# A change to a kernel

A Trainium2 kernel in raw Bass. Each change is traced through the code before it is run; then its result is given, and at the end why.

## The inputs

From the reference program:

~~~python
kernel_name = 'mk_xattn_ffn_d2_seqx_r8_412e62'
~~~

The reference program's inputs, by name, type and shape:

~~~text
x: float32 [8, 128, 256]
ctx_2048: float32 [8, 128, 256]
L0_xattn_encoding: float32 [2, 1, 1, 256, 8]
L0_xattn_Wq: float32 [128, 128]
L0_xattn_bq: float32 [128]
L0_xattn_Wk: float32 [128, 128]
L0_xattn_bk: float32 [128]
L0_xattn_Wv: float32 [128, 128]
L0_xattn_bv: float32 [128]
L0_xattn_Wm: float32 [128, 128]
L0_xattn_bm: float32 [128]
L0_ffn_router_weight: float32 [16, 256]
L0_ffn_e_bias: float32 [16]
L0_ffn_w_up: float32 [16, 256, 128]
L0_ffn_w_down: float32 [16, 128, 256]
L0_ffn_shared_up: float32 [256, 512]
L0_ffn_shared_down: float32 [512, 256]
L1_xattn_Wq: float32 [256, 256]
L1_xattn_Wk: float32 [256, 256]
L1_xattn_Wv: float32 [256, 256]
L1_ffn_W: float32 [256, 256]
L1_ffn_bias: float32 [256]
L1_ffn_rw1: float32 [64, 256]
L1_ffn_rb1: float32 [64]
L1_ffn_rw2: float32 [32, 64]
L1_ffn_rb2: float32 [32]
L1_ffn_A: float32 [16, 16, 256]
L1_ffn_B: float32 [16, 256, 16]
L1_ffn_gates: float32 [16]
~~~

## The kernel

This version passes the check below. Parts that the changes do not touch are left out, as marked.

~~~python
from contextlib import ExitStack
import numpy as np
import concourse.bass as bass
from concourse import mybir
F32 = mybir.dt.float32
BF16 = mybir.dt.bfloat16
I32 = mybir.dt.int32
ALU = mybir.AluOpType
ACT = mybir.ActivationFunctionType
AX_X = mybir.AxisListType.X
P = 128
NB = 8
D = 256
HD = 8
LN_EPS = 1e-5
RMS_EPS = 1e-6
SCALE = HD ** -0.5
# ... lines 18 to 20 left out
VROW = 40
QUADS = 4
# ... lines 23 to 34 left out
TILES = 2 * TOK // P + NE - 1
TILE_PAIRS = (TILES + 1) // 2
IN_DEPTH = 6
OUT_DEPTH = 4
CTX_PAIRS = NB // 2
class Steps:
    def __init__(self, eng, sem):
        self.eng, self.sem, self.base, self.n = eng, sem, 0, 0
    def then(self, ins):
        self.n += 1
        ins.then_inc(self.sem, 1)
        self.eng.wait_ge(self.sem, self.base + self.n)
# ... lines 47 to 51 left out
def build(nc, t, out):
    with ExitStack() as ctx:
        def sb(name, shape, dt=F32):
            return ctx.enter_context(nc.sbuf_tensor(name, shape, dt))
        def sem(name):
            return ctx.enter_context(nc.semaphore(name))
        psum = ctx.enter_context(nc.psum_tensor("psum", [P, 8, 512], F32))
# ... lines 59 to 64 left out
        ctx_all = sb("ctx_all", [P, NB, D])
# ... lines 66 to 85 left out
        vt = [sb(f"vt{i}", [P, 2, 16, VROW]) for i in range(2)]
# ... lines 87 to 104 left out
        before = sb("before", [P, P], BF16)
        ones16 = sb("ones16", [P, P], BF16)
        page_no = sb("page_no", [P, TILES, NE])
        earlier = sb("earlier", [P, 4, 4])
        beats = sb("beats", [P, 2, NB, 4, 4])
        zero_row = sb("zero_row", [P, D])
        pages = sb("pages", [P, 2, NE], I32)
        page_end = sb("page_end", [P, NE + 1])
        picked = sb("picked", [P, 2, NB, NE])
        slot_f = sb("slot_f", [P, 2 * NB])
        slots = sb("slots", [P, 2 * NB], I32)
        weight = sb("weight", [P, 2, NB])
        owner = sb("owner", [P, 2, TILES])
        inv_var = sb("inv_var", [P, NB])
        owner_i = sb("owner_i", [P, TILES], I32)
        hot_t = sb("hot_t", [P, NB, NE])
        top = [sb(f"top{i}", [P, NB]) for i in range(2)]
        top_i = sb("top_i", [P, NB])
        comb = sb("comb", [P, NB, NE])
# ... lines 124 to 129 stand in the diff
        ss = sb("ss", [P, 64])
        rs = sb("rs", [P, 64])
        qkn = sb("qkn", [P, 2, D])
        wd = sb("wd", [P, 2, 2 * D])
        wb = sb("wb", [P, 2, D])
        w1 = sb("w1", [P, 2, RH])
        w2 = sb("w2", [2 * RH, 2, NE])
        nrb1 = sb("nrb1", [2 * RH, 2])
        eh = sb("eh", [2 * RH, HALF // 2])
        zh = sb("zh", [2 * RH, HALF // 2])
        wxa = [sb(f"wxa{i}", [P, D]) for i in range(4)]
        wxaT = [sb(f"wxaT{i}", [P, 2, P]) for i in range(2)]
        scr = nc.dram_tensor("stack_scratch", (SETS, 2, P * 8, D), BF16, kind="Internal").ap()
        keys = nc.dram_tensor("key_scratch", (NB, P * 8, D), BF16, kind="Internal").ap()
        sorted_x = nc.dram_tensor("sorted_x", (TILES * P, D), F32, kind="Internal").ap()
        sorted_y = nc.dram_tensor("sorted_y", (TILES * P, D), F32, kind="Internal").ap()
        x_in = [sem(f"x_in{i}") for i in range(2)]
        w_in = sem("w_in")
# ... lines 148 to 152 left out
        misc_full = sem("misc_full")
# ... lines 154 to 156 left out
        pv_done = sem("pv_done")
# ... lines 158 to 208 left out
        k_rest = sem("k_rest")
# ... lines 210 to 212 left out
        k_fill = sem("k_fill")
        t_full = sem("t_full")
        t_done = sem("t_done")
        u_full = sem("u_full")
        w_done = sem("w_done")
        r_done = sem("r_done")
        s_done = sem("s_done")
        d_full = sem("d_full")
        y_out = sem("y_out")
        y_stored = [sem(f"y_stored{i}") for i in range(OUT_DEPTH)]
        gathered = [sem(f"gathered{i}") for i in range(NB)]
        xt_full = sem("xt_full")
        xt_free = sem("xt_free")
        wm_full = sem("wm_full")
        lg_full = sem("lg_full")
        lg_taken = sem("lg_taken")
        hot_ready = sem("hot_ready")
        rank_full = sem("rank_full")
# ... lines 231 to 237 stand in the diff
        roots_done = sem("roots_done")
        dve_step = sem("dve_step")
        pool_step = sem("pool_step")
        def misc(u):
            return psum[:, 4 + u % 3, :]
        def exp_buf(k):
            return psum[:, 2 * (k % 2):2 * (k % 2) + 2, :]
        def pv_bank(i):
            return psum[:, 6 + i, :]
        def ffn_x(b):
            return (qstk if b < NB // 2 else kstk)[2][:].rearrange("p k n -> p (k n)").bitcast(F32)[
                :, (b % 4) * D:(b % 4 + 1) * D]
        def f32_of(stack):
            return stack[:].rearrange("p k n -> p (k n)").bitcast(F32)
        def tile_x(n):
            k = n % IN_DEPTH
            return prob[k // 2][:, (k % 2) * 2 * D:(k % 2 + 1) * 2 * D]
        def tile_xT(n):
# ... lines 256 to 307 left out
        for use_ in PROLOGUE:
            PRO_AT[use_] = N_PRO
            N_PRO += banks_of(use_)
        A_AT, A_END = {}, N_PRO
        for b_ in range(NB):
            for spot_ in range(2 * PAIRS):
                for use_ in a_uses(b_, spot_):
                    A_AT[use_] = A_END
                    A_END += banks_of(use_)
        def first_use(start, uses, steps, flags, b):
            if isinstance(b, int):
                return start + sum(count(uses, steps, flags, x) for x in range(b))
            per = count(uses, steps, flags, 1)
            return start + count(uses, steps, flags, 0) - per + per * b
        CHUNK = NCH // 4
        FFN_IN = 16 * (2 * 4 + 2)
        B_EARLY = 6
        N_SHARED = NCH - NE
# ... lines 326 to 340 stand in the diff
            return 5 if use[0] in ("q", "dh", "dlg") or use in (("dxT", 1), ("dxT", 3), ("dxT", 5), ("dxT", 7)) else 4
        C_USES = (C_PRO + [(use_, home(use_)) for b_ in range(NB) for use_ in C_SLOTS[b_].values()]
                  + [(use_, home(use_)) for use_ in D_ORDER])
        C_ORDER = [use_ for use_, _ in C_USES]
        def c_bank(use):
            return psum[:, C_USES[C_ORDER.index(use)][1], :]
        def until(kinds, use):
            return len([x for x in C_ORDER[0:C_ORDER.index(use) + 1] if x[0] in kinds])
# ... lines 349 to 357 stand in the diff
        def wait_bank(eng, use):
            n = C_ORDER.index(use)
            for earlier_, bank_ in C_USES[0:n][::-1]:
# ... lines 361 to 366 stand in the diff
            return c_bank(use)[:, 0:D].rearrange("p (f n) -> p f n", f=2)
        def xt_bank(b):
            return psum[:, 4 + b % 2, :]
        wm_bank, lg_bank, rank_bank = psum[:, 6, 0:D], psum[:, 7, 0:NB * NE], psum[:, 6, 0:P + NE]
        def y_banks(y):
            return psum[:, 2:4, :] if y % 2 == 0 else psum[:, 4:6, :]
        def stack_rows(par, ten, half):
            return scr[par, ten].rearrange("(k r) n -> r k n", r=P)[:, 4 * half:4 * half + 4, :]
        def parts_count(b):
            return 96 * (b // SETS + 1) + 16 * (b % SETS == 0)
        def ones_of(eng, par):
            halves = vt[par][:].rearrange("m a (g t j) r -> m (a g) t j r", g=2, t=2)
            eng.memset(halves[:, :, 0, :, 24:25], 1.0)
            eng.memset(halves[:, :, 1, :, 17:18], 1.0).then_inc(pv_free, 1)
        def add_factors(eng):
            eng.tensor_tensor(qk[:], rope_ab[:, 0], rope_ab[:, 1], ALU.add).then_inc(qk_ready, 1)
        def take_rest(eng, par):
            eng.tensor_tensor(qk_rest[:], qk[:], parts[par][:, :, 0, :], ALU.subtract).then_inc(rest_done, 1)
        def take_third(eng, par, tens=slice(0, 2)):
            eng.tensor_tensor(parts[par][:, tens, 2, :], qk_rest[:, tens, :], parts[par][:, tens, 1, :], ALU.subtract
# ... lines 387 to 389 left out
        def _(sp):
# ... lines 391 to 397 left out
            sp.dma_start(ctx_all[:, 1, :], t["ctx"][1]).then_inc(ctx_in[1], 16)
# ... lines 399 to 475 left out
            for dst, name in ((wc[:], "wc"), (wd[:], "wd"), (wb[:], "wb"), (w1[:], "w1"), (w2[:], "w2"),
# ... lines 477 to 483 left out
            def keys_c_from_dram(b):
                sp.wait_ge(k_out[b], 48)
                if b >= SETS:
                    sp.wait_ge(st_full, NB * PAIRS + (b - SETS + 1) * C_STEPS)
# ... lines 488 to 513 left out
            sp.wait_ge(k_scaled, CTX_PAIRS)
# ... lines 515 to 517 left out
            for n in range(TILE_PAIRS):
                if n + IN_DEPTH < TILE_PAIRS:
# ... lines 520 to 524 left out
            for r in range(OUT_DEPTH):
                sp.wait_ge(y_stored[r], 16 * times_of(r, TILE_PAIRS, OUT_DEPTH))
# ... lines 527 to 552 left out
        def _(pe):
            def project(b, w, bank):
                src = xn[b % 2][:] if w == 0 else ctx_all[:, b, :]
# ... lines 556 to 558 left out
                last.then_inc(misc_full, 1)
            def values(b, bank):
                for mb in range(2):
                    last = nc.tensor.matmul(bank[:, mb * P:(mb + 1) * P], ctx_all[:, b, mb * P:(mb + 1) * P],
                                            wa[:, 4, :], start=True, stop=True)
                return last
            def max_scores(par, pair, u):
                for s in range(2):
# ... lines 567 to 573 left out
                    last.then_inc(misc_full, 1)
            def max_transpose(half, bank):
# ... lines 576 to 579 left out
                last.then_inc(misc_full, 1)
# ... lines 581 to 592 left out
            def pv(b, t):
# ... lines 594 to 598 left out
                for mb in range(2):
                    for j in range(4):
                        k, s = 2 * t + j // 2, j % 2
                        last = nc.tensor.matmul(
                            pv_bank(1)[32 * j:32 * j + 32, g * D:(g + 1) * D],
                            vt[b % 2][:, mb, 4 * t + j, 8:40] if low else vt[b % 2][:, mb, 4 * t + j, 0:32],
                            prob[(b * PAIRS + k) % 3][:, (2 * s + mb) * D:(2 * s + mb + 1) * D],
                            start=(low and mb == 0), stop=(not low and mb == 1), skip_group_check=True)
                last.then_inc(pv_done, 1)
# ... lines 608 to 619 left out
            nc.tensor.matmul(misc(0)[:, 0:1], wa[:, 5, :], cols[:, 4:5], start=True, stop=True).then_inc(misc_full, 1)
            for use in PROLOGUE[1:]:
                kind, b = use[0:2]
                u = PRO_AT[use]
                if u > 2 and kind != "max":
                    pe.wait_ge(misc_free, u - 2)
                if kind == "q":
                    pe.wait_ge(xn_ready, b + 1)
                    project(b, 0, misc(u))
                elif kind == "k":
                    pe.wait_ge(ctx_in[b], 16)
                    project(b, 2, misc(u))
                elif kind == "v":
                    values(0, misc(u)).then_inc(misc_full, 1)
                elif kind == "maxT":
# ... lines 635 to 642 left out
            def a_use(use, bank, u):
                kind, b = use[0:2]
                if kind != "max":
                    pe.wait_ge(misc_free, u - 2)
                if kind == "max":
# ... lines 648 to 650 left out
                elif kind == "q":
                    pe.wait_ge(xn_ready, b + 1)
                    project(b, 0, bank)
                elif kind == "k":
                    pe.wait_ge(ctx_rest, 16)
                    project(b, 2, bank)
                elif kind == "maxT":
                    pe.wait_ge(neg_done, 2 * b + use[2] + 1)
                    max_transpose(use[2], bank)
                else:
# ... lines 661 to 665 left out
                    last.then_inc(misc_full, 1)
            for b in range(NB):
                for spot in range(2 * PAIRS):
# ... lines 669 to 671 left out
                    elif spot % 2:
                        pass
                    elif step < PAIRS - 1:
                        scores(b, step + 1)
                    elif b + 1 < NB:
# ... lines 677 to 681 left out
            def transposes(blocks, bank):
                for n, blk in enumerate(blocks):
                    last = nc.tensor.transpose(bank[:, n * P:(n + 1) * P], blk, eye[:])
                last.then_inc(misc_full, 1)
            def up(c, g):
# ... lines 687 to 692 left out
                for f in range(2):
                    last = nc.tensor.matmul(psum[:, n % 2, :], wup[:, f, NE + g, :],
                                            xnT[:, f, c * HALF:(c + 1) * HALF], start=(f == 0), stop=(f == 1))
                last.then_inc(h_full, 1)
            def down(c, g):
                n = c * N_SHARED + g
                pe.wait_ge(a_done, n + 1)
                if n == 0:
                    pe.wait_ge(k_raw, CTX_PAIRS)
# ... lines 702 to 728 left out
            def turn_context(p):
# ... lines 730 to 733 left out
                for n in range(4):
                    last = nc.tensor.transpose(psum[:, 4 + p % 2, n * P:(n + 1) * P],
                                               ctx_all[:, 2 * p + n // 2, (n % 2) * P:(n % 2 + 1) * P], eye[:])
                last.then_inc(cT_full, 1)
            def project_keys(p):
                pe.wait_ge(cT_free, p + 1)
                for t_ in range(2):
                    for f in range(2):
                        last = nc.tensor.matmul(psum[:, p, t_ * D:(t_ + 1) * D],
                                                ctx_all[:, 2 * p + t_, f * P:(f + 1) * P], wc[:, f, D:2 * D],
                                                start=(f == 0), stop=(f == 1))
                last.then_inc(k_full, 1)
            def turn_keys(p):
                pe.wait_ge(k_scaled, p + 1)
                if p >= 2:
                    pe.wait_ge(k_rest, p - 1)
                else:
                    pe.wait_ge(y_free, 2)
                for n in range(4):
                    last = nc.tensor.transpose(psum[:, 4 + p % 2, n * P:(n + 1) * P], k_flat(p)[:, n * P:(n + 1) * P],
# ... lines 754 to 776 left out
            up(0, 0)
            up(0, 1)
            for n in range(2 * N_SHARED):
                down(n // N_SHARED, n % N_SHARED)
                if n + 2 < 2 * N_SHARED:
                    up((n + 2) // N_SHARED, (n + 2) % N_SHARED)
            def turn_rows(blocks, bank):
                for n, blk in enumerate(blocks):
                    last = nc.tensor.transpose(bank[:, n * P:(n + 1) * P], blk, eye[:])
                last.then_inc(misc_full, 1)
            def halves_of(buf):
                return [buf[:, f * P:(f + 1) * P] for f in range(2)]
            def project_queries(g, t_):
                for f in range(2):
                    last = nc.tensor.matmul(c_bank(("q", g))[:, t_ * D:(t_ + 1) * D], xT1[:, t_, f, :], wc[:, f, 0:D],
                                            start=(f == 0), stop=(f == 1))
                return last
            def c_use(use, done=0):
                kind, n = use
# ... lines 796 to 807 stand in the diff
                    wait_freed(pe, ("xT", n))
                    for t_ in range(done, len(GROUPS[n])):
                        last = project_queries(n, t_)
                    last.then_inc(misc_full, 1)
                elif kind == "qT":
                    wait_freed(pe, ("q", n))
                    turn_rows([x for t_ in range(len(GROUPS[n])) for x in halves_of(qkn[:, t_])], bank)
                elif kind == "o":
                    pe.wait_ge(o3_ready, NB + n + 1)
                    turn_rows(halves_of(o3), bank)
                elif kind == "dxT":
                    pe.wait_ge(xn_ready, 3 * NB + n + 1)
                    turn_rows(halves_of(xn[n % 2]), bank)
                elif kind == "dh":
                    wait_freed(pe, ("dxT", 4 * n + 3))
                    for s in range(2):
                        cols_of = slice(n * HALF + s * D, n * HALF + s * D + D)
                        for f in range(2):
                            last = nc.tensor.matmul(bank[RH * s:RH * s + RH, 0:D], w1[:, f, :], xnT[:, f, cols_of],
                                                    start=(f == 0), stop=(f == 1))
                    last.then_inc(misc_full, 1)
                else:
                    wait_freed(pe, ("dh", n))
                    for j in range(4):
                        last = nc.tensor.matmul(bank[:, j * NE:(j + 1) * NE], eh[:, (j % 2) * P:(j % 2 + 1) * P],
                                                w2[:, j // 2, :], start=True, stop=True)
                    last.then_inc(misc_full, 1)
            def scores_c(b, par, k, first=False):
                if not first:
                    pe.wait_ge(exp_done, NB * PAIRS + b * C_STEPS + k)
                if k % 2 == 0:
                    pe.wait_ge(stack_c[par][k // 2], 32 * (b // SETS + 1))
                for pp in range(2):
                    for ch in range(2):
                        for s in range(2):
                            at, rows = 2 * pp + ch, slice(ROWS * s, ROWS * s + ROWS)
                            last = nc.tensor.matmul(exp_buf(k)[:, s, at * P:(at + 1) * P],
                                                    kstk[par][rows, 2 * k + pp, ch * P:(ch + 1) * P],
                                                    qstk[par][rows, 2 * k + pp, ch * P:(ch + 1) * P],
                                                    start=True, stop=True)
                last.then_inc(st_full, 1)
            def pv_c(b, par, k):
# ... lines 850 to 856 stand in the diff
                        h = 4 * pp + j
                        at = 4 * (j % 2) + 2 * pp + j // 2
                        last = nc.tensor.matmul(pv_bank(b % 2)[32 * j:32 * j + 32, k * P:(k + 1) * P],
                                                v[:, 8 * k + h, 0:32] if pp else v[:, 8 * k + h, 8:40],
                                                prob[k % 2][:, at * P:(at + 1) * P],
                                                start=(pp == 0), stop=(pp == 1), skip_group_check=True)
                last.then_inc(pv_done, 1)
            def turn(n):
                pe.wait_ge(tile_in[n % IN_DEPTH], 16 * times_of(n % IN_DEPTH, n + 1, IN_DEPTH))
                if n >= 2:
                    pe.wait_ge(t_done, n - 1)
                for t_ in range(len(tiles_of(n))):
                    for f in range(2):
                        last = nc.tensor.transpose(psum[:, 6 + n % 2, (2 * t_ + f) * P:(2 * t_ + f + 1) * P],
                                                   tile_x(n)[:, (2 * t_ + f) * P:(2 * t_ + f + 1) * P], eye[:])
                last.then_inc(t_full, 1)
            def tile_up(n):
                pe.wait_ge(t_done, n + 1)
# ... lines 875 to 877 left out
                for t_ in range(len(tiles_of(n))):
                    for f in range(2):
                        last = nc.tensor.matmul(psum[:, n % 2, t_ * P:(t_ + 1) * P],
# ... lines 881 to 884 left out
            def tile_down(n, experts):
# ... lines 886 to 888 left out
                for t_, tile in enumerate(tiles_of(n)):
                    w = wdn[:, bass.ds(experts[tile], 1), :].rearrange("p o d -> p (o d)")
                    last = nc.tensor.matmul(psum[:, 2 + n % 2, t_ * D:(t_ + 1) * D],
                                            act2[n % 2][:, t_ * P:(t_ + 1) * P], w, start=True, stop=True)
                last.then_inc(d_full, 1)
            pe.wait_ge(lg_taken, 1)
            pe.wait_ge(slots_ready, 1)
            turn(0)
            turn(1)
            pe.wait_ge(owner_ready, 1)
            experts = owners_on(mybir.EngineType.PE)
            tile_up(0)
            pe.wait_ge(y_free, 1)
            for n in range(TILE_PAIRS):
                if n + 2 < TILE_PAIRS:
                    turn(n + 2)
                if n + 1 < TILE_PAIRS:
                    tile_up(n + 1)
                tile_down(n, experts)
# ... lines 908 to 915 stand in the diff
                    wait_freed(pe, ("xT", 2))
                    project_queries(2, 0)
                c_use(use, done=int(use == ("q", 2)))
            wait_freed(pe, ("qT", 1))
            scores_c(0, 0, 0)
            def slot_c(b):
                for spot in range(2 * C_STEPS):
                    step = spot // 2
                    if spot % 2:
                        pv_c(b, b % 2, step)
                    elif step < C_STEPS - 1:
                        scores_c(b, b % SETS, step + 1)
                    elif b + 1 < NB:
                        scores_c(b + 1, (b + 1) % SETS, 0)
                    if spot in C_SLOTS[b]:
                        c_use(C_SLOTS[b][spot])
            for b in range(NB):
                slot_c(b)
            def wide(b):
                if b >= 4:
                    pe.wait_ge(result, b - 3)
                for f in range(2):
                    last = nc.tensor.matmul(psum[:, b % 4, :], xnT[:, f, b * P:(b + 1) * P], wd[:, f, :],
                                            start=(f == 0), stop=(f == 1))
                last.then_inc(wide_done, 1)
            def flip_wxa(b):
# ... lines 942 to 944 left out
                for f in range(2):
                    last = nc.tensor.transpose(psum[:, 6 + b % 2, f * P:(f + 1) * P], wxa[b % 4][:, f * P:(f + 1) * P],
                                               eye[:])
                last.then_inc(wt_full, 1)
            def delta(b):
                pe.wait_ge(wt_done, b + 1)
                for f in range(2):
                    last = nc.tensor.matmul(psum[:, b % 4, 0:D], wxaT[b % 2][:, f, :], wb[:, f, :],
                                            start=False, stop=(f == 1), skip_group_check=True)
                last.then_inc(delta_done, 1)
            pe.wait_ge(exp_done, NB * (PAIRS + C_STEPS) + 1)
            wide(0)
            c_use(("dxT", 4))
            c_use(("dxT", 5))
            c_use(("o", 7))
            wide(1)
            c_use(("dxT", 6))
            wide(2)
            c_use(("dxT", 7))
            wide(3)
            c_use(("dh", 1))
# ... lines 966 to 969 left out
            c_use(("dlg", 1))
# ... lines 971 to 983 left out
        def _(act):
# ... lines 985 to 988 left out
            def first_parts(b):
# ... lines 990 to 992 left out
                nc.scalar.copy(parts[b % 2][:, :, 0, :], qk[:]).then_inc(hi_done, 1)
            def second_parts(b):
                act.wait_ge(rest_done, b + 1)
                nc.scalar.copy(parts[b % 2][:, :, 1, :], qk_rest[:]).then_inc(mid_done, 1)
            def take_values(b):
                u = A_AT["v+wm", b - 1]
                act.wait_ge(misc_full, u + 1)
                if b >= 2:
                    act.wait_ge(pv_done, QUADS * (b - 1))
                nc.scalar.copy(vt[b % 2][:, :, :, 8:16], misc(u)[:, 0:D].rearrange("m (a h d) -> m a h d", a=2, d=HD)
                               ).then_inc(v_taken, 1)
            act.dma_start(cols[:], t["cols"]).then_inc(w_in, 16)
            act.dma_start(ctx_all[:, 0, :], t["ctx"][0]).then_inc(ctx_in[0], 16)
            act.dma_start(eye[:], t["eye"]).then_inc(eye_in, 16)
            act.dma_start(eye16[:], t["eye16"]).then_inc(eye_in, 16)
            act.dma_start(ctx_all[:, 2, :], t["ctx"][2]).then_inc(ctx_in[2], 16)
# ... lines 1009 to 1023 left out
            act.dma_start(ctx_all[:, 3:NB, :], t["ctx"].rearrange("b p d -> p b d")[:, 3:NB, :]).then_inc(ctx_rest, 16)
# ... lines 1025 to 1040 left out
            def activate(c, g):
                n = c * N_SHARED + g
                act.wait_ge(h_full, n + 1)
                nc.scalar.activation(rel[n % 2][:], psum[:, n % 2, :], ACT.Relu).then_inc(relu_done, 1)
                act.wait_ge(relu_done, n + 1)
                nc.scalar.activation(act2[n % 2][:], rel[n % 2][:], ACT.Square).then_inc(a_done, 1)
            def take_x(b):
                act.wait_ge(xt_full, b + 1)
                nc.scalar.copy(xnT[:, :, b * P:(b + 1) * P], xt_bank(b)[:, 0:D].rearrange("p (f n) -> p f n", f=2)
# ... lines 1050 to 1054 left out
            def square_keys(p):
                act.wait_ge(k_full, p + 1)
                nc.scalar.activation(k_squares(p), psum[:, p, :], ACT.Square).then_inc(k_squared, 1)
                nc.scalar.copy(k_flat(p), psum[:, p, :]).then_inc(k_raw, 1)
            def keys_hi(p):
# ... lines 1060 to 1062 left out
                nc.scalar.copy(k_parts(p)[:, :, 0, :], psum[:, 4 + p % 2, :].rearrange("p (t n) -> p t n", t=2)
                               ).then_inc(k_hi, 1)
            def keys_mid(p):
                act.wait_ge(k_rest, p + 1)
                nc.scalar.copy(k_parts(p)[:, :, 1, :], qk_rest[:]).then_inc(k_mid, 1)
            def take_weights(n):
                if n >= 2:
                    act.wait_ge(u_full, n - 1)
                for t_, tile in enumerate(tiles_of(n)):
                    w = wup[:, :, bass.ds(experts[tile], 1), :].rearrange("p f o i -> p f (o i)")
                    last = nc.scalar.copy(tile_w(n, t_).rearrange("p (f i) -> p f i", f=2), w)
                last.then_inc(w_done, 1)
            for p in range(CTX_PAIRS):
                act.wait_ge(cT_full, p + 1)
                nc.scalar.copy(ctx_all[:, 2 * p:2 * p + 2, :].rearrange("p t n -> p (t n)"), psum[:, 4 + p % 2, :]
# ... lines 1078 to 1080 left out
            square_keys(CTX_PAIRS - 1)
# ... lines 1082 to 1088 left out
            for n in range(TILE_PAIRS):
                if 2 <= n + 1 < TILE_PAIRS:
# ... lines 1091 to 1093 left out
                nc.scalar.activation(rel[n % 2][:, 0:wide], psum[:, n % 2, 0:wide], ACT.Relu).then_inc(r_done, 1)
# ... lines 1095 to 1100 left out
            def squares(g):
                use, wide = ("q", g), D * len(GROUPS[g])
                wait_filled(act, use)
                if g >= 2:
                    wait_freed(act, ("q", g - 1))
                at = D * (g == 1)
                nc.scalar.activation(sq[:, at:at + wide], c_bank(use)[:, 0:wide], ACT.Square).then_inc(sq_done, 1)
            def first_parts_c(g):
                use, n = ("qT", g), len(GROUPS[g])
                wait_filled(act, use)
                if g < 2:
                    act.wait_ge(parts_out[g], parts_count(NB - 2 + g))
                else:
                    for b in GROUPS[g - 2]:
                        act.wait_ge(parts_c[b], 48)
                nc.scalar.copy(parts[g % 2][:, 0:n, 0, :], c_bank(use)[:, 0:n * D].rearrange("p (t n) -> p t n", t=n)
                               ).then_inc(hi_done, 1)
            def second_parts_c(g):
                n = len(GROUPS[g])
# ... lines 1120 to 1131 stand in the diff
                nc.scalar.copy(xT1[:, 0:n].rearrange("p t f n -> p (t f n)"), c_bank(use)[:, 0:n * D]
                               ).then_inc(x_copied, 1)
            def take_x_d(n):
                use = ("dxT", n)
                wait_filled(act, use)
                nc.scalar.copy(xnT[:, :, n * P:(n + 1) * P], turned_bank(use)).then_inc(x_copied, 1)
            def center(b):
                act.wait_ge(mean_ready, b - 3)
                nc.scalar.activation(xn[b % 2][:], xall[:, b, :], ACT.Identity, bias=nmean[:, b:b + 1]
                                     ).then_inc(xn_ready, 1)
            def silu_exp(c):
                use = ("dh", c)
                wait_filled(act, use)
                nc.scalar.activation(zh[:], c_bank(use)[:, 0:D], ACT.Identity, bias=nrb1[:, 0:1])
                nc.scalar.activation(eh[:], c_bank(use)[:, 0:D], ACT.Exp, bias=nrb1[:, 1:2], scale=-1.0
                                     ).then_inc(eh_done, 1)
# ... lines 1148 to 1154 stand in the diff
            squares(1)
            first_parts_c(0)
            second_parts_c(0)
            take_x_c(2)
            first_parts_c(1)
            second_parts_c(1)
            squares(2)
            def slot_c(b):
                for k in range(C_STEPS):
                    act.wait_ge(st_full, NB * PAIRS + b * C_STEPS + k + 1)
                    nc.scalar.activation(prob[k % 2][:], exp_buf(k).rearrange("p a n -> p (a n)"), ACT.Exp,
                                         scale=SCALE).then_inc(exp_done, 1)
                    if k == 0:
                        if b in (1, 3):
                            for x in GROUPS[3 + b // 3]:
                                center(x)
                        if b == 1:
# ... lines 1172 to 1182 stand in the diff
                        if b in (2, 4):
                            first_parts_c(3 + b // 4)
                        if b == 5:
                            take_x_d(0)
                            take_x_d(1)
                    if k == 3:
                        if b == 0:
                            first_parts_c(2)
                        if b in (1, 3):
                            squares(3 + b // 3)
                        if b in (2, 4):
                            second_parts_c(3 + b // 4)
                        if b == 5:
                            take_x_d(2)
                            take_x_d(3)
            for b in range(NB):
                slot_c(b)
            def take_wxa(b):
# ... lines 1201 to 1203 left out
                nc.scalar.copy(wxaT[b % 2][:], psum[:, 6 + b % 2, 0:D].rearrange("p (f n) -> p f n", f=2)
# ... lines 1205 to 1210 left out
            gap_exp(1)
# ... lines 1212 to 1214 left out
        def _(pool):
# ... lines 1216 to 1236 left out
            nc.gpsimd.memset(vt[1][:], 0.0).then_inc(init, 1)
# ... lines 1238 to 1243 left out
            def divide(b):
# ... lines 1245 to 1248 left out
                o = o2[:].rearrange("p (n g t d) -> p g n t d", g=2, t=2, d=HD)
                by = den[:].rearrange("p (g n t) -> p g n t", g=2, t=2)
                for g in range(2):
                    last = nc.gpsimd.tensor_tensor(
                        o[:, g], cells[:, g, :, 0:2 * HD].rearrange("p n (t d) -> p n t d", d=HD),
                        by[:, g].unsqueeze(3).broadcast_to((P, 8, 2, HD)), ALU.mult)
# ... lines 1255 to 1304 left out
            for p in range(CTX_PAIRS):
# ... lines 1306 to 1311 left out
            def normalize_d(n):
                if n in (0, 4):
                    pool.wait_ge(roots_done, 1 + n // 4)
                if n >= 2:
                    wait_filled(pool, ("dxT", n - 2))
                else:
                    wait_freed(pool, ("xT", 4))
                nc.gpsimd.tensor_scalar(xn[n % 2][:], xall[:, n, :], nmean[:, n:n + 1], rstd[:, n:n + 1],
                                        ALU.add, ALU.mult).then_inc(xn_ready, 1)
            for r in range(OUT_DEPTH):
                pool.wait_ge(y_stored[r], 16 * times_of(r, TILE_PAIRS, OUT_DEPTH))
            for b in range(6):
                gather(b)
            third_c(0)
            for b in (6, 7):
                gather(b)
            def add_experts(b):
                pool.wait_ge(gathered[b], 32)
                for k in range(2):
                    steps.then(nc.gpsimd.tensor_scalar(gather_buf(b, k), gather_buf(b, k), weight[:, k, b:b + 1], 1.0,
                                                       ALU.mult, ALU.mult))
# ... lines 1333 to 1348 stand in the diff
            steps = Steps(dve, dve_step)
            def rsqrt(o, var, scale, eps, n, work=None):
                v, a = work or (rs_v[:, 0:n], rs_a[:, 0:n])
                steps.then(nc.vector.tensor_scalar(v, var, scale * ROOT_GAIN ** 2,
                                                   eps if not isinstance(eps, float) else eps * ROOT_GAIN ** 2,
                                                   ALU.mult, ALU.add))
                steps.then(nc.vector.tensor_scalar(o.bitcast(I32), v.bitcast(I32), -0.5, float(RSQRT_GUESS),
                                                   ALU.mult, ALU.add))
                roots_rest(o, v, a)
            def roots(o, v, a):
                steps.then(nc.vector.tensor_scalar(o.bitcast(I32), v.bitcast(I32), -0.5, float(RSQRT_GUESS),
                                                   ALU.mult, ALU.add))
                roots_rest(o, v, a)
            def roots_rest(o, v, a):
                for gain in (1.0, STEP_GAIN):
                    steps.then(nc.vector.tensor_tensor(a, o, v, ALU.mult))
                    steps.then(nc.vector.tensor_tensor(a, a, o, ALU.mult))
                    steps.then(nc.vector.scalar_tensor_tensor(out=a, in0=a, scalar=-10 / 3 * gain, in1=a,
# ... lines 1367 to 1398 left out
            def take_values(par, bank):
                return nc.vector.tensor_copy(vt[par][:, :, :, 8:16],
                                             bank[:, 0:D].rearrange("m (a h d) -> m a h d", a=2, d=HD))
# ... lines 1402 to 1411 left out
            def flip(b):
                dve.wait_ge(pv_done, b * QUADS + QUADS)
                nc.vector.transpose(pvT[:], pv_bank(1)).then_inc(pv_free, 1)
                dve.wait_ge(pv_free, b + 3)
                nc.vector.reciprocal(den[:].rearrange("p (x t) -> p x t", t=2),
                                     pvT[:].rearrange("p (x r) -> p x r", r=32)[:, :, 2 * HD:2 * HD + 2]
# ... lines 1418 to 1421 left out
            steps.then(nc.vector.memset(vt[0][:], 0.0))
# ... lines 1423 to 1433 left out
            for use in PROLOGUE:
                kind, b = use[0:2]
                u = PRO_AT[use]
                dve.wait_ge(misc_full, u + 1)
                if kind == "cb":
                    nc.vector.tensor_scalar(cb[:], misc(u)[:, 0:1], cols[:, 5:6], None, ALU.add).then_inc(misc_free, 1)
                elif kind == "v":
                    take_values(0, misc(u)).then_inc(misc_free, 1)
                elif kind == "max":
                    row_max(use[2], 0, misc(u))
                    dve.wait_ge(misc_full, u + 2)
                    row_max(use[2], 1, misc(u + 1))
                elif kind == "maxT":
                    take_maxT(0, misc(u))
                else:
                    if b and kind == "k":
                        dve.wait_ge(qk_ready, b + 1)
                    factors(int(kind == "k"), misc(u))
                    if (kind, b) == ("q", 0):
# ... lines 1453 to 1462 left out
                    if (kind, b) == ("q", 1):
# ... lines 1464 to 1466 left out
            def a_use(use, bank, u):
                kind, b = use[0:2]
                dve.wait_ge(misc_full, u + 1)
                if kind == "max":
# ... lines 1471 to 1473 left out
                    dve.wait_ge(misc_full, u + 2)
                    row_max(use[2], 1, misc(u + 1))
                elif kind == "q":
                    dve.wait_ge(qk_ready, b + 1)
                    factors(0, bank)
                elif kind == "k":
                    factors(1, bank)
                elif kind == "maxT":
# ... lines 1482 to 1619 left out
            def take_turned(n):
                dve.wait_ge(t_full, n + 1)
                nc.vector.tensor_copy(used(tile_xT(n), n), used(psum[:, 6 + n % 2, :], n)).then_inc(t_done, 1)
            def take_tile_y(n):
# ... lines 1624 to 1626 left out
                nc.vector.tensor_copy(used(tile_y(n), n), used(psum[:, 2 + n % 2, :], n)).then_inc(y_out, 1)
# ... lines 1628 to 1636 left out
            def attend_norm(first, n, added=False):
                if added:
                    pass
                elif first < 4:
# ... lines 1641 to 1656 left out
            def heads(v):
                return v.rearrange("n (h d) -> n h d", d=HD)
# ... lines 1659 to 1662 left out
            def scale_keys(p):
                dve.wait_ge(k_raw, p + 1)
                nc.vector.tensor_tensor(heads(k_flat(p)), heads(k_flat(p)), rope_ab[:, 0, 0, 64 * p:64 * p + 64
                                        ].unsqueeze(2).broadcast_to((P, 64, HD)), ALU.mult).then_inc(k_scaled, 1)
            def rest_keys(p):
# ... lines 1668 to 1670 left out
                nc.vector.tensor_tensor(qk_rest[:], psum[:, 4 + p % 2, :].rearrange("p (t n) -> p t n", t=2),
                                        k_parts(p)[:, :, 0, :], ALU.subtract).then_inc(k_rest, 1)
            def root_queries(g):
# ... lines 1674 to 1678 left out
                for t_, b in enumerate(blocks):
                    last = nc.vector.tensor_scalar(rs_v[:, 32 * t_:32 * t_ + 32], ss[:, 32 * t_:32 * t_ + 32],
                                                   ROOT_GAIN ** 2 / HD, eps_v[:, b:b + 1], ALU.mult, ALU.add)
                steps.then(last)
                roots(rs[:, 0:n], rs_v[:, 0:n], rs_a[:, 0:n])
                nc.vector.tensor_tensor(heads(qkn[:].rearrange("n t c -> n (t c)")[:, 0:8 * n]), heads(c_bank(use)[:, 0:8 * n]),
                                        rs[:, 0:n].unsqueeze(2).broadcast_to((P, n, HD)), ALU.mult
                                        ).then_inc(misc_free, 1)
            def rest_queries(g):
                use, n = ("qT", g), len(GROUPS[g])
                dve.wait_ge(hi_done, NB + g + 1)
                dve.wait_ge(lo_done, NB + g)
                if g == 0:
                    dve.wait_ge(k_lo, CTX_PAIRS)
                nc.vector.tensor_tensor(qk_rest[:, 0:n, :], c_bank(use)[:, 0:n * D].rearrange("p (t n) -> p t n", t=n),
                                        parts[g % 2][:, 0:n, 0, :], ALU.subtract).then_inc(misc_free, 1)
            def add_attended(b):
                use = ("o", b)
                wait_filled(dve, use)
                nc.vector.tensor_tensor(rows_of(b), c_bank(use)[:, 0:D], rows_of(b), ALU.add).then_inc(misc_free, 1)
                wait_freed(dve, use)
                steps.then(bn_stats_of(b, 1))
            def divide_c(b):
                dve.wait_ge(pv_done, NB * QUADS + (b + 1) * C_STEPS)
# ... lines 1703 to 1705 left out
                steps.then(nc.vector.reciprocal(den[:].rearrange("p (x t) -> p x t", t=2),
                                                cells[:, :, 2 * HD:2 * HD + 2]))
                for i in range(2):
                    last = nc.vector.tensor_tensor(
                        o2[:, i * P:(i + 1) * P].rearrange("p (n g t d) -> p g n t d", n=4, t=2, d=HD),
                        cells[:, 8 * i:8 * i + 8, 0:2 * HD].rearrange("p (g n) (t d) -> p g n t d", g=2, d=HD),
                        den[:, 16 * i:16 * i + 16].rearrange("p (g n t) -> p g n t", g=2, t=2).unsqueeze(4
                            ).broadcast_to((P, 2, 4, 2, HD)), ALU.mult)
# ... lines 1714 to 1721 left out
            for p in range(CTX_PAIRS - 1):
                reduce_keys(p)
            steps.then(reduce_keys(CTX_PAIRS - 1))
            rsqrt(rope_ab[:, 0, 0, :], rope_ab[:, 0, 1, :], 1.0 / HD, RMS_EPS, D, (qk[:, 0, :], qk[:, 1, :]))
            for p in range(CTX_PAIRS):
                scale_keys(p)
            add_shared(0)
            for n in range(TILE_PAIRS + 2):
                if n < TILE_PAIRS:
# ... lines 1731 to 1755 left out
            def hidden(c):
                use = ("dh", c)
# ... lines 1758 to 1761 left out
            def picks_of(c):
                use = ("dlg", c)
# ... lines 1764 to 1767 left out
                nc.vector.tensor_tensor(lg, c_bank(use)[:, 0:4 * NE].rearrange("p (b e) -> p b e", e=NE), row[0], ALU.add
# ... lines 1769 to 1818 left out
            def weigh(b):
# ... lines 1820 to 1822 left out
                nc.vector.tensor_tensor(wxa[b % 4][:].rearrange("p (e r) -> p e r", e=NE),
                                        psum[:, b % 4, D:2 * D].rearrange("p (e r) -> p e r", e=NE),
# ... lines 1825 to 1827 left out
            def finish(b):
                dve.wait_ge(delta_done, b + 1)
                nc.vector.tensor_tensor(xall[:, b, :], psum[:, b % 4, 0:D], xall[:, b, :], ALU.add
# ... lines 1831 to 1833 left out
            wait_filled(dve, ("dxT", 5))
# ... lines 1835 to 1851 left out
def layouts(inp):
    a = {k: np.asarray(v) for k, v in inp.items()}
    half, p4, s, d = np.meshgrid(np.arange(2), np.arange(4), np.arange(2), np.arange(HD), indexing="ij")
# ... lines 1855 to 1857 left out
    k_, s_, d_ = np.meshgrid(np.arange(PAIRS), np.arange(2), np.arange(HD), indexing="ij")
    v0 = (16 * d_ + 8 * (k_ // 4) + 4 * s_ + k_ % 4).ravel()
    j_, g_, e_ = np.meshgrid(np.arange(4), np.arange(4), np.arange(HD), indexing="ij")
# ... lines 1861 to 1868 left out
    enc = a["L0_xattn_encoding"].reshape(2, D, HD)
# ... lines 1870 to 1879 left out
    ch, hf, pm, sm, dm = np.meshgrid(np.arange(2), np.arange(2), np.arange(4), np.arange(2), np.arange(HD), indexing="ij")
    hd = 16 * hf + 4 * (2 * ch + sm) + pm
    q1, kv1 = (HD * hd + dm).ravel(), (2 * (HD * hd + dm)).ravel()
    pr, cv, sv, dv = np.meshgrid(np.arange(PAIRS), np.arange(2), np.arange(2), np.arange(HD), indexing="ij")
    v1 = (2 * (HD * (16 * (pr // 4) + 4 * (2 * cv + sv) + pr % 4) + dv) + 1).ravel()
    wkv = np.concatenate([a["L1_xattn_Wk"], a["L1_xattn_Wv"]], axis=0)
    wc = blocks(np.concatenate([a["L1_xattn_Wq"][q1].T, wkv[kv1].T, wkv[v1].T], axis=1))
# ... lines 1887 to 1892 left out
    t = {"wr": blocks(a["L0_ffn_router_weight"].T), "rows": np.broadcast_to(row, (P, row.size)),
         "wup": np.concatenate([up, s_up], axis=2), "wdn": np.concatenate([dn, s_dn], axis=1),
         "wc": wc, "wd": blocks(np.concatenate([a["L1_ffn_W"].T, wA], axis=1)), "wb": blocks(wB),
# ... lines 1896 to 1899 left out
def kernel(**inputs):
# ... lines 1901 to 1904 left out
    t = {k[3:]: nc.dram_tensor(k, v.shape, mybir.dt.from_np(v.dtype), kind="ExternalInput").ap()
         for k, v in arrays.items()}
    out = nc.dram_tensor("out_0", (NB, P, D), F32, kind="ExternalOutput").ap()
    build(nc, t, out)
    return run_bass_kernel_spmd(nc, [arrays], core_ids=[0]).results[0]["out_0"]
~~~

## The check

Each version is built for the chip and then run in the instruction-level simulator with its race detector on. The run must end, and the outputs must be finite and agree with the reference within bounds. A version can fail by a data race, a semaphore race, a deadlock, NaN or inf, wrong values, a read of memory that it has not written, or a refusal by the build. The simulator fills memory that was never written with NaN and refuses most reads of bytes that still belong to an earlier tile. The race detector takes semaphore waits and drains, with what follows from them, as order. Queue order serves between TensorE's matmuls and transposes, except in the row-tile case below; on another engine it does not order a compute instruction's write after an earlier compute instruction's read, whatever the distance. It also counts as data races, when nothing orders them, two engines on one PSUM bank and 32-partition quadrant, reads included; two matmuls from different row tiles of one tiling mode into one bank and quadrant; and two Pool instructions in which different Q7 cores both read or both write the same 16 partitions, the cores being counted from each operand's start partition. A wait on an engine's compute instruction covers its earlier compute instructions. Most reads of SBUF or PSUM bytes last written under another tensor's name are refused, padding included.

## Change 1, to the kernel above

~~~diff
--- before.py
+++ after.py
@@ -124,6 +124,7 @@
         rel = [sb(f"rel{i}", [P, HALF]) for i in range(2)]
         act2 = [sb(f"act2{i}", [P, HALF]) for i in range(2)]
         wc = sb("wc", [P, 2, 3 * D])
+        v_flat = sb("v_flat", [P, NB - 2, D])
         eps_v = sb("eps_v", [P, NB])
         xT1 = sb("xT1", [P, 2, 2, P])
         sq = sb("sq", [P, 2 * D])
@@ -231,7 +232,9 @@
         k_raw = sem("k_raw")
         slots_ready = sem("slots_ready")
         weights_ready = sem("weights_ready")
+        v_full = sem("v_full")
         v_copied = sem("v_copied")
+        vt_filled = sem("vt_filled")
         x_copied = sem("x_copied")
         mean_ready = sem("mean_ready")
         experts_added = sem("experts_added")
@@ -326,15 +329,15 @@
         B_END = A_END
         C_STEPS = 4
         GROUPS = [(0,), (1,), (2, 3), (4, 5), (6, 7)]
-        C_PRO = [(("v", 0), 4), (("xT", 0), 6), (("q", 0), 5), (("xT", 1), 7), (("q", 1), 4), (("qT", 0), 0),
+        C_PRO = [(("xT", 0), 6), (("q", 0), 5), (("xT", 1), 7), (("q", 1), 4), (("qT", 0), 0),
                  (("xT", 2), 6), (("qT", 1), 1), (("q", 2), 5)]
-        C_SLOTS = {0: {0: ("v", 1), 5: ("qT", 2)},
-                   1: {0: ("v", 2), 2: ("xT", 3), 3: ("o", 0), 5: ("q", 3)},
-                   2: {0: ("v", 3), 3: ("qT", 3), 5: ("o", 1)},
-                   3: {0: ("v", 4), 2: ("xT", 4), 3: ("o", 2), 5: ("q", 4)},
-                   4: {0: ("v", 5), 3: ("qT", 4), 5: ("o", 3)},
-                   5: {0: ("v", 6), 2: ("dxT", 0), 3: ("dxT", 1), 4: ("o", 4), 5: ("dxT", 2), 6: ("dxT", 3), 7: ("dh", 0)},
-                   6: {0: ("v", 7), 4: ("o", 5), 5: ("dlg", 0)},
+        C_SLOTS = {0: {5: ("qT", 2)},
+                   1: {2: ("xT", 3), 3: ("o", 0), 5: ("q", 3)},
+                   2: {3: ("qT", 3), 5: ("o", 1)},
+                   3: {2: ("xT", 4), 3: ("o", 2), 5: ("q", 4)},
+                   4: {3: ("qT", 4), 5: ("o", 3)},
+                   5: {2: ("dxT", 0), 3: ("dxT", 1), 4: ("o", 4), 5: ("dxT", 2), 6: ("dxT", 3), 7: ("dh", 0)},
+                   6: {4: ("o", 5), 5: ("dlg", 0)},
                    7: {5: ("o", 6)}}
         D_ORDER = [("dxT", 4), ("dxT", 5), ("o", 7), ("dxT", 6), ("dxT", 7), ("dh", 1), ("dlg", 1)]
         def home(use):
@@ -349,9 +352,7 @@
         def wait_filled(eng, use):
             eng.wait_ge(misc_full, B_END + C_ORDER.index(use) + 1)
         def wait_freed(eng, use):
-            if use[0] == "v":
-                eng.wait_ge(v_copied, until(("v",), use))
-            elif use[0] in ("xT", "dxT"):
+            if use[0] in ("xT", "dxT"):
                 eng.wait_ge(x_copied, until(("xT", "dxT"), use))
             else:
                 eng.wait_ge(misc_free, B_END + until(("q", "qT", "o", "dh", "dlg"), use))
@@ -361,6 +362,10 @@
                 if bank_ == C_USES[n][1]:
                     wait_freed(eng, earlier_)
                     break
+        def v_bank(b):
+            return psum[:, 4 + b % 4, (b // 4) * D:(b // 4 + 1) * D]
+        def vt_values(b):
+            return vt[b % 2][:].rearrange("m a h r -> m (a h) r")[:, :, 8:16]
         def group_of(b):
             return [g for g, blocks in enumerate(GROUPS) if b in blocks][0]
         def turned_bank(use):
@@ -796,12 +801,7 @@
                 bank = c_bank(use)
                 if not done:
                     wait_bank(pe, use)
-                if kind == "v":
-                    for f in range(2):
-                        last = nc.tensor.matmul(bank[:, 0:D], ctx_all[:, n, f * P:(f + 1) * P], wc[:, f, 2 * D:3 * D],
-                                                start=(f == 0), stop=(f == 1))
-                    last.then_inc(misc_full, 1)
-                elif kind == "xT":
+                if kind == "xT":
                     pe.wait_ge(xn_ready, 2 * NB + GROUPS[n][-1] + 1)
                     turn_rows([x for b in GROUPS[n] for x in halves_of(xn[b % 2])], bank)
                 elif kind == "q":
@@ -850,7 +850,10 @@
                 pe.wait_ge(exp_done, NB * PAIRS + b * C_STEPS + k + 2)
                 if k == 0:
                     pe.wait_ge(pv_free, NB + b + 1)
-                    wait_freed(pe, ("v", b))
+                    if b < 2:
+                        pe.wait_ge(v_copied, b + 1)
+                    else:
+                        pe.wait_ge(vt_filled, b - 1)
                 v = vt[par][:].rearrange("m a h r -> m (a h) r")
                 for pp in range(2):
                     for j in range(4):
@@ -908,8 +911,18 @@
                 if n in (1, 2, 5, 8):
                     turn_keys({1: 0, 2: 1, 5: 2, 8: 3}[n])
             pe.wait_ge(k_rest, CTX_PAIRS)
+            pe.wait_ge(k_rest, CTX_PAIRS)
+            pe.wait_ge(t_done, TILE_PAIRS)
+            for b in range(NB):
+                if b >= 4:
+                    pe.wait_ge(v_copied, b - 3)
+                for f in range(2):
+                    last = nc.tensor.matmul(v_bank(b), ctx_all[:, b, f * P:(f + 1) * P], wc[:, f, 2 * D:3 * D],
+                                            start=(f == 0), stop=(f == 1))
+                last.then_inc(v_full, 1)
             pe.wait_ge(r_done, TILE_PAIRS)
             pe.wait_ge(y_out, TILE_PAIRS)
+            pe.wait_ge(v_copied, NB)
             for use, _ in C_PRO:
                 if use == ("qT", 1):
                     wait_bank(pe, ("q", 2))
@@ -1120,12 +1133,11 @@
                 wait_freed(act, ("qT", g))
                 nc.scalar.copy(parts[g % 2][:, 0:n, 1, :], qk_rest[:, 0:n, :]).then_inc(mid_done, 1)
             def take_values_c(b):
-                use = ("v", b)
-                wait_filled(act, use)
-                if b >= 2:
-                    act.wait_ge(pv_done, NB * QUADS + (b - 1) * C_STEPS)
-                nc.scalar.copy(vt[b % 2][:].rearrange("m a h r -> m (a h) r")[:, :, 8:16],
-                               c_bank(use)[:, 0:D].rearrange("m (h d) -> m h d", d=HD)).then_inc(v_copied, 1)
+                act.wait_ge(v_full, b + 1)
+                if b < 2:
+                    nc.scalar.copy(vt_values(b), v_bank(b).rearrange("m (h d) -> m h d", d=HD)).then_inc(v_copied, 1)
+                else:
+                    nc.scalar.copy(v_flat[:, b - 2, :], v_bank(b)).then_inc(v_copied, 1)
             def take_x_c(g):
                 use, n = ("xT", g), len(GROUPS[g])
                 wait_filled(act, use)
@@ -1148,7 +1160,8 @@
             def gap_exp(c):
                 act.wait_ge(gap_done, c + 1)
                 nc.scalar.activation(top_i[:, 0:4], top_i[:, 0:4], ACT.Exp).then_inc(egap_done, 1)
-            take_values_c(0)
+            for b in range(NB):
+                take_values_c(b)
             take_x_c(0)
             squares(0)
             take_x_c(1)
@@ -1172,11 +1185,8 @@
                             second_parts_c(2)
                         if b == 6:
                             silu_exp(0)
-                    if k == 1:
-                        if b + 1 < NB:
-                            take_values_c(b + 1)
-                        if b == 7:
-                            gap_exp(0)
+                    if k == 1 and b == 7:
+                        gap_exp(0)
                     if k == 2:
                         if b in (1, 3):
                             take_x_c(3 + b // 3)
@@ -1333,16 +1343,29 @@
                 steps.then(nc.gpsimd.tensor_tensor(gather_buf(b, 0), gather_buf(b, 0), gather_buf(b, 1), ALU.add))
                 nc.gpsimd.tensor_tensor(xall[:, b, :], gather_buf(b, 0), xall[:, b, :], ALU.add
                                         ).then_inc(experts_added, 1)
+            def fill_values(b):
+                pool.wait_ge(v_copied, NB)
+                pool.wait_ge(pv_done, NB * QUADS + (b - 1) * C_STEPS)
+                nc.gpsimd.tensor_copy(vt_values(b), v_flat[:, b - 2, :].rearrange("m (h d) -> m h d", d=HD)
+                                      ).then_inc(vt_filled, 1)
             pool.wait_ge(weights_ready, 1)
             third_c(1)
             add_experts(4)
             add_experts(5)
             third_c(2)
+            fill_values(2)
             add_experts(6)
             add_experts(7)
+            fill_values(3)
             third_c(3)
+            fill_values(4)
+            fill_values(5)
             third_c(4)
-            for n in range(NB - 1):
+            fill_values(6)
+            for n in range(4):
+                normalize_d(n)
+            fill_values(7)
+            for n in range(4, NB - 1):
                 normalize_d(n)
         @block.vector
         def _(dve):
~~~

### Trace

1. The hunks in order.
- New SBUF `v_flat` [P, 6, 256] fp32, 6144 bytes per partition.
- New semaphores `v_full`, `vt_filled`.
- The "v" uses leave `C_PRO` and `C_SLOTS`, which shifts `C_ORDER` and the predecessors in bank 4.
- `wait_freed` loses its "v" branch.
- New `v_bank(b)`: bank 4 + b % 4, columns (b // 4)·256 onward. New `vt_values(b)`.
- `c_use` loses the "v" matmuls.
- `pv_c` waits on `v_copied` for b < 2, else on `vt_filled`.
- PE computes all eight value blocks into banks 4 to 7 before `C_PRO`.
- `take_values_c` waits on `v_full` and copies to `vt` (b < 2) or `v_flat`.
- ACT runs all eight copies first; the k == 1 call goes.
- Pool gains `fill_values(2..7)`.

2. Value matmuls against earlier users of banks 4 to 7. Banks 4 and 5 held `turn_keys` output: p = 2 in bank 4, p = 3 in bank 5. `rest_keys` reads them and raises `k_rest`; PE waits `k_rest` ≥ 4, as the old ("v", 0) in bank 4 did. `keys_hi` also reads them, and `rest_keys` consumes its output `k_parts(p)[:, :, 0, :]`; the waits of `rest_keys` are left out. Banks 6 and 7 held `turn(n)`, read by `take_turned`, and `pe.wait_ge(t_done, TILE_PAIRS)` covers every such read. The `r_done` and `y_out` waits that now come later guard banks 0 to 3 (`psum[:, n % 2]`, `psum[:, 2 + n % 2]`), which these matmuls never touch.

3. Two blocks per bank. b = 0: bank 4, columns 0:256. b = 3: bank 7. b = 4: bank 4, columns 256:512, after `v_copied` ≥ 1, the copy of b = 0. b = 7: bank 7 after `v_copied` ≥ 4, the copy of b = 3. Can ACT read a bank while PE writes it? Each bank has two writers, and the second waits for the first block's copy. The Trainium skill, "PSUM — Partial Sum Buffer", states that a first matmul clears written-bits over the bank but leaves data; the earlier block is already copied out, and each group's two matmuls are consecutive. `pe.wait_ge(v_copied, NB)` frees all four banks before `C_PRO`.

4. ACT copies. `v_full` rises once per block and ACT waits b + 1. `vt_values(1)` is now written before layer-1 attention; the last readers of `vt[1]` are layer-0 `pv` matmuls, earlier on PE than the matmul that raises `v_full` to 2. MATMULs complete in program order per the Trainium skill, "TensorE: Matmul & The Clock Gate", so that wait covers them. Shapes: [P, 32, 8] on both sides; `v_flat[:, b - 2, :]` and `v_bank(b)` are both [P, 256]. ACT may read PSUM. `v_copied` ends at 8, as before.

5. `fill_values` counts. Both operands are SBUF starting at partition 0, legal for Pool. `v_flat` is written by ACT under that name, and `v_copied` ≥ 8 covers all six rows. With NB·QUADS = 32, `fill_values(2)` waits `pv_done` ≥ 36, the end of block 0, last reader of `vt[0]`. `fill_values(5)` waits 48, block 3, `vt[1]`. `fill_values(7)` waits 56, block 5. `pv_c(2)` waits `vt_filled` ≥ 1, `pv_c(7)` ≥ 6. Increments come from one queue in order 2 to 7. The columns of ones (24 and 17) lie outside 8:16.

6. Does the Pool order close a cycle? `pv_c(b)` step 0 is spot 1 of slot b.
- `fill_values(2)` needs slot 0 and follows `third_c(2)`, which needs ("qT", 2) at slot 0 spot 5 and `second_parts_c(2)` at ACT b = 1, k = 0. `add_experts(6)` and `(7)` come after; by name they feed group 4, centred at ACT b = 3. The lines that consume `experts_added` are left out.
- `fill_values(3)` needs slot 1. `third_c(3)` needs `second_parts_c(3)` at ACT b = 2, k = 3, which needs `pv_c(2)`, released by `fill_values(2)`.
- `fill_values(5)` needs slot 3, which needs no fill later than fill 3. `third_c(4)` needs ACT b = 4, k = 3, hence fill 4, already issued.
- `fill_values(6)` needs slot 4. `normalize_d(0)` follows, needed at slot 5 spot 2; it waits ("xT", 4), freed in slot 3.
- `normalize_d(2)` and `(3)` wait for ("dxT", 0) and ("dxT", 1) at spots 2 and 3; `fill_values(7)` needs spot 7, whose ("dxT", 2) and ("dxT", 3) were normalised before it. `normalize_d(4)` is needed only after slot 7.
No printed wait points backward.

7. New bank predecessors. `home` gives bank 5 to q, dh, dlg and odd dxT, bank 4 to the rest. Bank 4 now runs ("q", 1), ("xT", 3), ("o", 0), ("qT", 3), ("o", 1), and so on. ("q", 1) has no predecessor and step 3 frees the bank. ("xT", 3) waits ("q", 1); ("qT", 2) at slot 0 spot 5 also sits in bank 4, so the corrected chain is ("q", 1), ("qT", 2), ("xT", 3). `misc_full` loses the eight increments together with the `C_ORDER` entries, and `misc_free` never counted "v". A "qT" bank is read by `first_parts_c` and by `rest_queries`, which waits `hi_done`, so its `misc_free` covers both.

8. Waits lost with the removed blocks: `prob[k % 2]`. The exp at (b, k) overwrites what `pv_c` read two steps earlier. ACT waits `st_full` for `scores_c(b, k)`. PE order is scores k+1, pv k, so scores(b, k) follows pv(b, k − 2): for (1, 0), scores sits at slot 0 spot 6, after pv(0, 2) at spot 5; for (1, 1), at slot 1 spot 0, after pv(0, 3) at spot 7. The `st_full` wait gives that order without the removed `pv_done` wait.

9. Lost ordering among ACT's own tiles. `rel`, `sq`, `parts`, `xT1`, `zh` and `eh` keep their waits. `center(x)` at b = 1 writes `xn[0]`, `xn[1]`, read by ("xT", 2) in `C_PRO`, ahead of the scores it waits on. At b = 3 the reader is ("xT", 3) in slot 1, also ahead. `silu_exp(0)` and `gap_exp(0)` have their own waits. The removed `wait_bank` for "v" gave PE knowledge of DVE progress at spot 0; `xT1` rewritten by `take_x_c(4)` at b = 3 was read by ("q", 3) in slot 1, earlier than its `wait_filled`. `qkn` rewritten by `root_queries(4)` follows ("qT", 3) on PE through ("q", 4).

10. Space. The growth is 6 KiB per partition; many allocations are left out, so the total cannot be formed.

11. Weighing. The printed lines show no certain fault. The open items are SBUF room and the left-out waits of `third_c`, `attend_norm` and `rest_keys`. The riskiest new access is the b ≥ 4 matmul into a bank that ACT has been reading, closed by `pe.wait_ge(v_copied, b - 3)`; next is Pool's overwrite of `vt`, closed by `pool.wait_ge(pv_done, NB * QUADS + (b - 1) * C_STEPS)`. The version is expected to pass.

Verdict before the run: it passes the check (chance of passing: 70 in 100).

### Result

The version passed the check. It also gave the right result on a Trainium2 chip.

## Why change 1 passed

A near version failed with a data race:

~~~text
PsumBankConflict: PSUM bank conflict (core 0): Activation READ(psum) and the earlier PE WRITE(psum) both use PSUM bank 4, partitions 0-31, and nothing orders them: the earlier instruction is PE instruction #1160 and engine Activation is only synchronized with PE instructions through #1158.
Prior Instruction I-2394 :  PE Matmult out=[dt.float32@psum_set+2304:[[4096, 128], [1, 256]]] in=[dt.float32@wc_set+1280:[[1536, 128], [1, 256]], dt.float32@ctx_all_set+384:[[2048, 128], [1, 128]]] start_tensor_calc=False stop_tensor_calc=True tile_size=(128, 128) tile_position=(0, 0)  update:S[v_full]++1
[cut]
~~~

From that version to this one:

~~~diff
--- before.py
+++ after.py
@@ -364,5 +364,5 @@
                     break
         def v_bank(b):
-            return psum[:, 4 + b // 2, (b % 2) * D:(b % 2 + 1) * D]
+            return psum[:, 4 + b % 4, (b // 4) * D:(b // 4 + 1) * D]
         def vt_values(b):
             return vt[b % 2][:].rearrange("m a h r -> m (a h) r")[:, :, 8:16]
@@ -915,4 +915,6 @@
             pe.wait_ge(t_done, TILE_PAIRS)
             for b in range(NB):
+                if b >= 4:
+                    pe.wait_ge(v_copied, b - 3)
                 for f in range(2):
                     last = nc.tensor.matmul(v_bank(b), ctx_all[:, b, f * P:(f + 1) * P], wc[:, f, 2 * D:3 * D],
~~~

The weakest place is the new value loop, which packs eight blocks into banks 4 to 7 while ACT copies them out. The deciding rule is the message's, and the Trainium skill's "PSUM — Partial Sum Buffer" agrees: two engines collide on one bank and quadrant even at different columns.

The near version used `4 + b // 2`, so blocks 0 and 1 shared bank 4. I-2394 writes at 2304 = 4·512 + 256 and reads `ctx_all` at 384 = 256 + 128: block 1's second matmul. The ACT read is cut from the message; the one read of bank 4 that fits its numbers is block 0's copy, whose `act.wait_ge(v_full, b + 1)` covers block 0 alone, PE #1158; block 1 ends at #1160.

With `4 + b % 4`, blocks 0 to 3 take four separate banks and block b ≥ 4 shares with b − 4. `pe.wait_ge(v_copied, b - 3)` holds that write until the copy of b − 4 has finished (1 for block 4, 4 for block 7). No run of the new mapping without that wait is shown; it would leave block 4's write unordered against block 0's copy. Pool's overwrite of `vt` is held by `pv_done` at 36 for block 2 and 56 for block 7, the last step of block b − 2.

The trace in hindsight. Step 3 decided it: it paired the blocks per bank and named `pe.wait_ge(v_copied, b - 3)`. The near run confirms that kind of risk, though for blocks 0 and 1 under the other mapping. Step 7 first says that ("xT", 3) waits for ("q", 1), which is false, and corrects itself: the predecessor in bank 4 is ("qT", 2). One false statement stays uncorrected: step 7's "`misc_free` never counted "v"". The prologue's `take_values(0, misc(u)).then_inc(misc_free, 1)` counts one; the claim holds for the `C_ORDER` uses, and the change leaves the prologue alone. Step 2 rested on the left-out waits of `rest_keys`, step 6 on those of `third_c` and the consumers of `experts_added`, and step 10 had no total. The pass settles these: the 6144 bytes fit, the Pool order ends, and no race was reported.

To carry over. When a change packs several matmul outputs into one PSUM bank, list the blocks per bank and check that each later write waits for the copy of the earlier block, or that the copy waits for every write into the bank. Between two engines, disjoint columns give no protection within a bank and quadrant.
